# A change to a kernel

A Trainium2 kernel in Tile for eight cores. Each change is traced through the code before it is run; then its result is given, and at the end why.

## The reference

~~~python
import numpy as np
import jax
import jax.numpy as jnp
def _softmax(x, axis=-1):
    return jax.nn.softmax(x, axis=axis)
def _gelu(x):
    return jax.nn.gelu(x, approximate=True)
def _silu(x):
    return jax.nn.silu(x)
def _sigmoid(x):
    return jax.nn.sigmoid(x)
def _layernorm(x, axis=-1, eps=1e-5):
    m = jnp.mean(x, axis=axis, keepdims=True)
    v = jnp.var(x, axis=axis, keepdims=True)
    return (x - m) / jnp.sqrt(v + eps)
def _scatter_add(tgt, idx, src, axis=0):
    return tgt.at[idx].add(src)
def _segment_sum(src, seg, n):
    return jax.ops.segment_sum(src, seg, n)
kernel_name = 'mk_conv_seq_d1_conv_nchw256_4e88a3'
def setup_float32(seed: int = 0):
    np.random.seed(seed)
    _w = jnp.asarray
    def _rec_inputs():
        import jax
        import jax.numpy as jnp
        _gk = jax.random.key(0)
        x = -8.015e-05 + 0.9999 * jax.random.normal(jax.random.fold_in(_gk, 1), (32, 256, 80, 80), jnp.float32)
        return x
    x = _rec_inputs()
    def _L0_conv_setup():
        import jax, jax.numpy as jnp
        import numpy as np
        E = 4
        K = 2
        BN_EPS = 0.001
        def _silu(y):
            return y * jax.nn.sigmoid(y)
        def _bn_silu_nchw(y, g, b, m, v):
            scale = (g / jnp.sqrt(v + BN_EPS))[None, :, None, None]
            shift = (b - m * g / jnp.sqrt(v + BN_EPS))[None, :, None, None]
            return _silu(y * scale + shift)
        key = jax.random.key(0)
        ks = jax.random.split(key, 20)
        B, C1, C2, H, W = (32, 256, 256, 80, 80)
        c_ = C2 // 2
        s = 0.05
        return {'x': jax.random.normal(ks[0], (B, C1, H, W), jnp.float32), 'w1': jax.random.normal(ks[1], (c_, C1), jnp.float32) * s, 'bn1_g': jax.random.uniform(ks[2], (c_,), jnp.float32, 0.5, 1.5), 'bn1_b': jax.random.normal(ks[3], (c_,), jnp.float32) * s, 'bn1_m': jax.random.normal(ks[4], (c_,), jnp.float32) * s, 'bn1_v': jax.random.uniform(ks[5], (c_,), jnp.float32, 0.5, 1.5), 'router_w': jax.random.normal(ks[6], (E, c_), jnp.float32) * s, 'router_b': jax.random.normal(ks[7], (E,), jnp.float32) * s, 'ew': jax.random.normal(ks[8], (E, c_, c_, 3, 3), jnp.float32) * s, 'ebn_g': jax.random.uniform(ks[9], (E, c_), jnp.float32, 0.5, 1.5), 'ebn_b': jax.random.normal(ks[10], (E, c_), jnp.float32) * s, 'ebn_m': jax.random.normal(ks[11], (E, c_), jnp.float32) * s, 'ebn_v': jax.random.uniform(ks[12], (E, c_), jnp.float32, 0.5, 1.5), 'w3': jax.random.normal(ks[13], (C2, c_), jnp.float32) * s, 'bn3_g': jax.random.uniform(ks[14], (C2,), jnp.float32, 0.5, 1.5), 'bn3_b': jax.random.normal(ks[15], (C2,), jnp.float32) * s, 'bn3_m': jax.random.normal(ks[16], (C2,), jnp.float32) * s, 'bn3_v': jax.random.uniform(ks[17], (C2,), jnp.float32, 0.5, 1.5)}
    _L0_conv_all = _L0_conv_setup()
    _L0_conv_in = {k: v for k, v in _L0_conv_all.items() if k in ('w1', 'bn1_g', 'bn1_b', 'bn1_m', 'bn1_v', 'router_w', 'router_b', 'ew', 'ebn_g', 'ebn_b', 'ebn_m', 'ebn_v', 'w3', 'bn3_g', 'bn3_b', 'bn3_m', 'bn3_v', )}
    del _L0_conv_all
    return {
        "x": x,
        "L0_conv_w1": _L0_conv_in["w1"],
        "L0_conv_bn1_g": _L0_conv_in["bn1_g"],
        "L0_conv_bn1_b": _L0_conv_in["bn1_b"],
        "L0_conv_bn1_m": _L0_conv_in["bn1_m"],
        "L0_conv_bn1_v": _L0_conv_in["bn1_v"],
        "L0_conv_router_w": _L0_conv_in["router_w"],
        "L0_conv_router_b": _L0_conv_in["router_b"],
        "L0_conv_ew": _L0_conv_in["ew"],
        "L0_conv_ebn_g": _L0_conv_in["ebn_g"],
        "L0_conv_ebn_b": _L0_conv_in["ebn_b"],
        "L0_conv_ebn_m": _L0_conv_in["ebn_m"],
        "L0_conv_ebn_v": _L0_conv_in["ebn_v"],
        "L0_conv_w3": _L0_conv_in["w3"],
        "L0_conv_bn3_g": _L0_conv_in["bn3_g"],
        "L0_conv_bn3_b": _L0_conv_in["bn3_b"],
        "L0_conv_bn3_m": _L0_conv_in["bn3_m"],
        "L0_conv_bn3_v": _L0_conv_in["bn3_v"],
    }
def reference_float32(x, L0_conv_w1, L0_conv_bn1_g, L0_conv_bn1_b, L0_conv_bn1_m, L0_conv_bn1_v, L0_conv_router_w, L0_conv_router_b, L0_conv_ew, L0_conv_ebn_g, L0_conv_ebn_b, L0_conv_ebn_m, L0_conv_ebn_v, L0_conv_w3, L0_conv_bn3_g, L0_conv_bn3_b, L0_conv_bn3_m, L0_conv_bn3_v):
    import jax
    import jax.numpy as jnp
    def _L0_conv_ref(x, w1, bn1_g, bn1_b, bn1_m, bn1_v, router_w, router_b, ew, ebn_g, ebn_b, ebn_m, ebn_v, w3, bn3_g, bn3_b, bn3_m, bn3_v):
        import jax, jax.numpy as jnp
        import numpy as np
        E = 4
        K = 2
        BN_EPS = 0.001
        def _silu(y):
            return y * jax.nn.sigmoid(y)
        def _bn_silu_nchw(y, g, b, m, v):
            scale = (g / jnp.sqrt(v + BN_EPS))[None, :, None, None]
            shift = (b - m * g / jnp.sqrt(v + BN_EPS))[None, :, None, None]
            return _silu(y * scale + shift)
        B, C1, H, W = x.shape
        c_ = w1.shape[0]
        x_in = _bn_silu_nchw(jnp.einsum('bchw,oc->bohw', x, w1), bn1_g, bn1_b, bn1_m, bn1_v)
        tokens = x_in.transpose(0, 2, 3, 1).reshape(-1, c_)
        N = tokens.shape[0]
        logits = tokens @ router_w.T + router_b
        probs = jax.nn.softmax(logits, axis=-1)
        topw, topi = jax.lax.top_k(probs, K)
        topw = topw / jnp.sum(topw, axis=-1, keepdims=True)
        wd = jnp.zeros((N, E), tokens.dtype).at[jnp.arange(N)[:, None], topi].set(topw)
        center = ew[:, :, :, 1, 1]
        ye = jnp.einsum('nc,eoc->neo', tokens, center)
        inv = ebn_g / jnp.sqrt(ebn_v + BN_EPS)
        ye = _silu(ye * inv[None] + (ebn_b - ebn_m * inv)[None])
        out_moe = jnp.einsum('neo,ne->no', ye, wd)
        out_moe = out_moe.reshape(B, H, W, c_).transpose(0, 3, 1, 2)
        x_out = _bn_silu_nchw(jnp.einsum('bchw,oc->bohw', out_moe, w3), bn3_g, bn3_b, bn3_m, bn3_v)
        return x_out + x
    def _gn(v, G=32, eps=1e-5):
        B_, C_, H_, W_ = v.shape
        g = v.reshape(B_, G, C_ // G, H_, W_)
        m = jnp.mean(g, axis=(2, 3, 4), keepdims=True)
        s = jnp.var(g, axis=(2, 3, 4), keepdims=True)
        return ((g - m) / jnp.sqrt(s + eps)).reshape(v.shape)
    def _ln_c(v, eps=1e-6):
        m = jnp.mean(v, axis=1, keepdims=True)
        s = jnp.var(v, axis=1, keepdims=True)
        return (v - m) / jnp.sqrt(s + eps)
    def _ln_t(v, eps=1e-5):
        m = jnp.mean(v, axis=-1, keepdims=True)
        s = jnp.var(v, axis=-1, keepdims=True)
        return (v - m) / jnp.sqrt(s + eps)
    def _to_tokens(v):
        B_, C_, H_, W_ = v.shape
        return v.reshape(B_, C_, H_ * W_).transpose(0, 2, 1)
    def _from_tokens(t, like):
        B_, C_, H_, W_ = like.shape
        return t.transpose(0, 2, 1).reshape(B_, C_, H_, W_)
    x = _L0_conv_ref(x, L0_conv_w1, L0_conv_bn1_g, L0_conv_bn1_b, L0_conv_bn1_m, L0_conv_bn1_v, L0_conv_router_w, L0_conv_router_b, L0_conv_ew, L0_conv_ebn_g, L0_conv_ebn_b, L0_conv_ebn_m, L0_conv_ebn_v, L0_conv_w3, L0_conv_bn3_g, L0_conv_bn3_b, L0_conv_bn3_m, L0_conv_bn3_v)
    return x
_drawn_inputs = setup_float32
def setup_float32(seed=0):
    import zlib
    import numpy as np
    out = dict(_drawn_inputs(seed))
    spreads = {}
    factors = {'L0_conv_bn1_g': 3.337,
     'L0_conv_bn1_b': 8.0,
     'L0_conv_bn1_m': 8.0,
     'L0_conv_bn1_v': 4.463,
     'L0_conv_router_b': 6.003,
     'L0_conv_ebn_g': 4.929,
     'L0_conv_ebn_b': 8.0,
     'L0_conv_ebn_m': 7.935,
     'L0_conv_ebn_v': 8.0,
     'L0_conv_bn3_g': 4.229,
     'L0_conv_bn3_v': 7.827}
    for name, (base, spread) in spreads.items():
        noise = np.random.default_rng([zlib.crc32(name.encode()), seed]).standard_normal(out[name].shape)
        drawn = base * np.exp(spread * noise) if base else spread * noise
        out[name] = jnp.asarray(drawn.astype(out[name].dtype))
    for name, factor in factors.items():
        out[name] = (out[name] * factor).astype(out[name].dtype)
    return out
def setup_inputs():
    return {k: jnp.asarray(v).astype(jnp.bfloat16) for k, v in setup_float32(0).items()}
def reference(**inputs):
    out = reference_float32(**{k: v.astype(jnp.float32) for k, v in inputs.items()})
    return jax.tree.map(lambda v: v.astype(jnp.bfloat16), out)
~~~

## The kernel

This version passes the check below.

~~~python
from concourse import bass, mybir
from concourse.libnrt import PhysicalAddress, get_dma_mask_from_physical, logical_to_physical_core_id
from concourse.masks import make_identity
BF = mybir.dt.bfloat16
F32 = mybir.dt.float32
ALU = mybir.AluOpType
ACTF = mybir.ActivationFunctionType
AX = mybir.AxisListType
NB = 4
T = 800
H2 = 400
TT = 100
NT = T // TT
ROUNDS = 32
E = 4
EPS = 0.001
P0 = "L0_conv_"
def input_shard_spec():
    return {"x": (None, None, ("core_a", "core_b", "hbm"), None)}
def _pa(logical):
    return PhysicalAddress.from_phys(logical_to_physical_core_id(logical, 0))
def kernel(tc, ins, outs):
    nc = tc.nc
    out = outs[0]
    POOL = mybir.EngineType.Pool
    pid = nc.partition_id()
    is0 = pid == 0
    oo = out[:].rearrange("b (h c) y x -> b c h (y x)", h=2)
    xx = ins["x"][:].rearrange("b (h c) y x -> b c h (y x)", h=2)
    with (
        tc.sbuf_pool(name="const", bufs=1) as cp,
        tc.sbuf_pool(name="slots", bufs=1) as sp,
        tc.sbuf_pool(name="xin", bufs=4) as xp,
        tc.sbuf_pool(name="work", bufs=2) as wp,
        tc.sbuf_pool(name="fin", bufs=3) as fp,
        tc.sbuf_pool(name="route", bufs=2) as rp,
        tc.psum_pool(name="mm", bufs=3) as pp,
        tc.psum_pool(name="lg", bufs=2) as lp,
    ):
        ident = cp.tile([128, 128], BF, name="ident")
        make_identity(nc, ident[:])
        w1r = cp.tile([128, 256], BF, name="w1r")
        nc.sync.dma_start(out=w1r[:], in_=ins[P0 + "w1"][:])
        vec = cp.tile([28, 128], BF, name="vec")
        for i, n in enumerate(("bn1_g", "bn1_b", "bn1_m", "bn1_v")):
            nc.scalar.dma_start(out=vec[i:i + 1, :], in_=ins[P0 + n][:].unsqueeze(0))
        for i, n in enumerate(("ebn_g", "ebn_b", "ebn_m", "ebn_v")):
            nc.scalar.dma_start(out=vec[4 + 4 * i:8 + 4 * i, :], in_=ins[P0 + n][:])
        for i, n in enumerate(("bn3_g", "bn3_b", "bn3_m", "bn3_v")):
            nc.sync.dma_start(out=vec[20 + 2 * i:22 + 2 * i, :], in_=ins[P0 + n][:].rearrange("(h c) -> h c", h=2))
        rwr = cp.tile([4, 128], BF, name="rwr")
        nc.sync.dma_start(out=rwr[:], in_=ins[P0 + "router_w"][:])
        rbb = cp.tile([128, E], BF, name="rbb")
        nc.sync.dma_start(out=rbb[:], in_=ins[P0 + "router_b"][:].unsqueeze(0).to_broadcast([128, E]))
        ewr = cp.tile([128, E, 1152], BF, name="ewr")
        nc.scalar.dma_start(out=ewr[:], in_=ins[P0 + "ew"][:].rearrange("e o c a b -> o e (c a b)"))
        w3r = cp.tile([128, 2, 128], BF, name="w3r")
        nc.sync.dma_start(out=w3r[:], in_=ins[P0 + "w3"][:].rearrange("(h o) c -> o h c", h=2))
        def tr(dst, src, n, m):
            ps = lp.tile([128, 128], BF, name="tps", tag="lg")
            nc.tensor.transpose(ps[:m, :n], src, ident[:n, :n])
            nc.vector.tensor_copy(dst, ps[:m, :n])
        w1T = cp.tile([128, 2, 128], BF, name="w1T")
        for k in range(2):
            tr(w1T[:, k, :], w1r[:, k * 128:(k + 1) * 128], 128, 128)
        vt = cp.tile([128, 28], F32, name="vt")
        tr(vt[:], vec[:], 28, 128)
        rwT = cp.tile([128, E], BF, name="rwT")
        tr(rwT[:], rwr[:], 4, 128)
        ewc = cp.tile([128, E, 128], BF, name="ewc")
        nc.vector.tensor_copy(ewc[:], ewr[:].rearrange("o e (c k) -> o e c k", k=9)[:, :, :, 4])
        ewT = cp.tile([128, E, 128], BF, name="ewT")
        for e in range(E):
            tr(ewT[:, e, :], ewc[:, e, :], 128, 128)
        w3T = cp.tile([128, 2, 128], BF, name="w3T")
        for h in range(2):
            tr(w3T[:, h, :], w3r[:, h, :], 128, 128)
        sc = cp.tile([128, 7], F32, name="sc")
        sh = cp.tile([128, 7], F32, name="sh")
        var = cp.tile([128, 7], F32, name="var")
        for o, n, base in ((0, 1, 0), (1, 4, 4), (5, 2, 20)):
            nc.vector.tensor_scalar(out=var[:, o:o + n], in0=vt[:, base + 3 * n:base + 4 * n], scalar1=EPS, scalar2=None, op0=ALU.add)
        nc.scalar.activation(out=var[:], in_=var[:], func=ACTF.Sqrt)
        nc.vector.reciprocal(out=var[:], in_=var[:])
        for o, n, base in ((0, 1, 0), (1, 4, 4), (5, 2, 20)):
            s = slice(o, o + n)
            nc.vector.tensor_tensor(out=sc[:, s], in0=var[:, s], in1=vt[:, base:base + n], op=ALU.mult)
            nc.vector.tensor_tensor(out=sh[:, s], in0=sc[:, s], in1=vt[:, base + 2 * n:base + 3 * n], op=ALU.mult)
            nc.vector.tensor_tensor(out=sh[:, s], in0=vt[:, base + n:base + 2 * n], in1=sh[:, s], op=ALU.subtract)
        nc.vector.tensor_scalar(out=sc[:, 5:7], in0=sc[:, 5:7], scalar1=0.5, scalar2=None, op0=ALU.mult)
        rbt = cp.tile([128, NT, E], F32, name="rbt")
        for t in range(NT):
            nc.gpsimd.tensor_copy(rbt[:, t, :], rbb[:])
        tri = cp.tile([128, NT, E, E], F32, name="tri")
        nc.gpsimd.memset(tri[:], 0.0)
        for e in range(1, E):
            nc.gpsimd.memset(tri[:, :, e, 0:e], 1.0)
        slots = [sp.tile([128, 8, 2 * T], BF, name=f"slot{i}") for i in range(NB)]
        xts, xis, wds, yes, prs, fins = {}, {}, {}, {}, {}, {}
        def load(b):
            xts[b] = xt = xp.tile([128, 2, T], BF, name="xt")
            nc.sync.dma_start(out=xt[:], in_=xx[b])
        def conv(b):
            xt = xts[b]
            ps = pp.tile([128, 2, 512], F32, name="ps", tag="mm")
            for k in range(2):
                for j in range(2):
                    nc.tensor.matmul(ps[:, j, :H2], lhsT=w1T[:, k, :], rhs=xt[:, k, j * H2:(j + 1) * H2], start=(k == 0), stop=(k == 1))
            xis[b] = xi = wp.tile([128, T], BF, name="xi")
            nc.scalar.activation(out=xi[:].rearrange("p (j t) -> p j t", j=2), in_=ps[:, :, :H2], func=ACTF.Silu, scale=sc[:, 0:1], bias=sh[:, 0:1])
        def route(b):
            xi = xis[b]
            pl = lp.tile([128, NT, E], F32, name="pl", tag="lg")
            for t in range(NT):
                nc.tensor.matmul(pl[:TT, t, :], lhsT=xi[:, t * TT:(t + 1) * TT], rhs=rwT[:], start=True, stop=True)
            L = rp.tile([128, NT, E], F32, name="L")
            nc.vector.tensor_tensor(out=L[:TT], in0=pl[:TT], in1=rbt[:TT], op=ALU.add)
            lj = L[:TT].unsqueeze(2).to_broadcast([TT, NT, E, E])
            le = L[:TT].unsqueeze(3).to_broadcast([TT, NT, E, E])
            gt = rp.tile([128, NT, E, E], F32, name="gt")
            eq = rp.tile([128, NT, E, E], F32, name="eq")
            nc.vector.tensor_tensor(out=eq[:TT], in0=lj, in1=le, op=ALU.is_equal)
            nc.vector.tensor_tensor(out=gt[:TT], in0=lj, in1=le, op=ALU.is_gt)
            nc.vector.tensor_tensor(out=eq[:TT], in0=eq[:TT], in1=tri[:TT], op=ALU.mult)
            nc.vector.tensor_tensor(out=gt[:TT], in0=gt[:TT], in1=eq[:TT], op=ALU.add)
            rank = rp.tile([128, NT, E], F32, name="rank")
            nc.vector.tensor_reduce(out=rank[:TT], in_=gt[:TT], axis=AX.X, op=ALU.add)
            mask = rp.tile([128, NT, E], F32, name="mask")
            nc.vector.tensor_scalar(out=mask[:TT], in0=rank[:TT], scalar1=1.5, scalar2=None, op0=ALU.is_lt)
            ml = rp.tile([128, NT, E], F32, name="ml")
            nc.vector.tensor_tensor(out=ml[:TT], in0=mask[:TT], in1=L[:TT], op=ALU.mult)
            s2 = rp.tile([128, NT], F32, name="s2")
            nc.vector.tensor_reduce(out=s2[:TT], in_=ml[:TT], axis=AX.X, op=ALU.add)
            d = rp.tile([128, NT, E], F32, name="d")
            nc.vector.scalar_tensor_tensor(out=d[:TT], in0=s2[:TT].unsqueeze(2).to_broadcast([TT, NT, E]), scalar=-0.5, in1=L[:TT], op0=ALU.mult, op1=ALU.add)
            nc.scalar.activation(out=d[:TT], in_=d[:TT], func=ACTF.Tanh)
            wds[b] = wd = rp.tile([128, NT, E], BF, name="wd")
            nc.vector.scalar_tensor_tensor(out=wd[:TT], in0=d[:TT], scalar=1.0, in1=mask[:TT], op0=ALU.add, op1=ALU.mult)
        def expert(b, e):
            xi = xis[b]
            pe_ = pp.tile([128, 2, 512], F32, name="pe_", tag="mm")
            for j in range(2):
                nc.tensor.matmul(pe_[:, j, :H2], lhsT=ewT[:, e, :], rhs=xi[:, j * H2:(j + 1) * H2], start=True, stop=True)
            yes[b, e] = ye = wp.tile([128, T], BF, name="ye")
            nc.scalar.activation(out=ye[:].rearrange("p (j t) -> p j t", j=2), in_=pe_[:, :, :H2], func=ACTF.Silu, scale=sc[:, 1 + e:2 + e], bias=sh[:, 1 + e:2 + e])
        def weigh(b, e):
            if e == 0:
                prs[b] = wp.tile([128, E, T], BF, name="pr")
            wd, ye, pr = wds[b], yes[b, e], prs[b]
            pb = pp.tile([128, 2, 512], F32, name="pb", tag="mm")
            for t in range(NT):
                j, q = divmod(t, NT // 2)
                nc.tensor.matmul(pb[:, j, q * TT:(q + 1) * TT], lhsT=wd[:TT, t, e:e + 1].to_broadcast([TT, 128]), rhs=ident[:TT, :TT], start=True, stop=True)
            nc.vector.tensor_tensor(out=pr[:, e, :].rearrange("p (j t) -> p j t", j=2), in0=pb[:, :, :H2], in1=ye[:].rearrange("p (j t) -> p j t", j=2), op=ALU.mult)
        def last(b, h):
            if h == 0:
                fins[b] = fp.tile([128, 2, T], BF, name="fin")
            pr, fin, xt = prs[b], fins[b], xts[b]
            po = pp.tile([128, 2, 512], F32, name="po", tag="mm")
            for e in range(E):
                for j in range(2):
                    nc.tensor.matmul(po[:, j, :H2], lhsT=w3T[:, h, :], rhs=pr[:, e, j * H2:(j + 1) * H2], start=(e == 0), stop=(e == E - 1))
            so = wp.tile([128, T], BF, name="so")
            nc.scalar.activation(out=so[:].rearrange("p (j t) -> p j t", j=2), in_=po[:, :, :H2], func=ACTF.Silu, scale=sc[:, 5 + h:6 + h], bias=sh[:, 5 + h:6 + h])
            nc.vector.tensor_tensor(out=fin[:, h, :], in0=so[:], in1=xt[:, h, :], op=ALU.add)
        def compute(b):
            nxt = b + 1 < ROUNDS
            if b == 0:
                load(0)
                load(1)
                conv(0)
                route(0)
                expert(0, 0)
            if b + 2 < ROUNDS:
                load(b + 2)
            weigh(b, 0)
            expert(b, 1)
            if nxt:
                conv(b + 1)
            weigh(b, 1)
            expert(b, 2)
            if nxt:
                route(b + 1)
            weigh(b, 2)
            expert(b, 3)
            weigh(b, 3)
            if nxt:
                expert(b + 1, 0)
            last(b, 0)
            last(b, 1)
            return fins[b]
        with tc.collective(replica_groups=[list(range(8))], shared_outs=[s[:] for s in slots], sems=2 * NB) as cc:
            recv, ack = cc.sems[:NB], cc.sems[NB:]
            for b in range(ROUNDS):
                fin = compute(b)
                s = b % NB
                slot = slots[s]
                for arm in tc.SwitchCoreId([POOL], n=128):
                    r = arm.logical % 8
                    base = arm.logical - r
                    me = int(arm)
                    if r == 0:
                        if b == 0:
                            cc.wait_entry_barrier(synchronizes=[k[:] for k in slots])
                        total = 0
                        peers = []
                        free = 0xFFFF
                        for q in (4, 5, 6, 7, 1, 2, 3):
                            to = _pa(base + q)
                            mask = get_dma_mask_from_physical(me, to.phys)
                            total += bin(get_dma_mask_from_physical(to.phys, me)).count("1")
                            bit = 1 << ((mask & free).bit_length() - 1)
                            free &= ~bit
                            peers.append((to, bit))
                        if b >= NB:
                            to, bit = peers[0]
                            cc.remote_sem_update(ack[s], pid=to.pnc, routing_id=to.rid, dma_engine_mask=bit, release=[slot[:]])
                            cc.remote_dma_fused([
                                bass.RemoteDMATransfer(dma_engine_mask=bit, srcs=[], dsts=[bass.Dst(None, rid=to.rid, pnc=to.pnc, write_sem=ack[s].sem)])
                                for to, bit in peers[1:]
                            ])
                        cc.wait_inc(recv[s], total, acquire=[slot[:]])
                    else:
                        to = _pa(base)
                        mask = get_dma_mask_from_physical(me, to.phys)
                        if b >= NB:
                            cc.wait_inc(ack[s], 1, block_collective=True)
                        cc.remote_dma(slot[:, r], fin[:].rearrange("p h t -> p (h t)"), remote_sem=recv[s], pid=to.pnc, routing_id=to.rid, dma_engine_mask=mask)
                dst = oo[b].rearrange("c h (r t) -> c r h t", r=8)
                nc.sync.dma_start(out=dst[:, 0], in_=fin[:], cond=is0)
                for r in range(1, 8):
                    nc.sync.dma_start(out=dst[:, r], in_=slot[:, r].rearrange("c (h t) -> c h t", h=2), cond=is0)
~~~

## The check

Each version is built for the chip and then run in the instruction-level simulator with its race detector on. The run must end, and the outputs must be finite and agree with the reference within bounds. A version can fail by a data race, a semaphore race, a deadlock, NaN or inf, wrong values, a read of memory that it has not written, or a refusal by the build. The simulator fills memory that was never written with NaN and refuses most reads of bytes that still belong to an earlier tile. Tile gives a tile its slot at its first write; tiles of one tag take their slots in the order in which the code first writes them, while other ready work may be reordered; a deadlock over slots is found when the kernel is built.

## Change 1, to the kernel above

~~~diff
--- before.py
+++ after.py
@@ -11,12 +11,13 @@
 H2 = 400
 TT = 100
 NT = T // TT
+NX = 4
 ROUNDS = 32
 E = 4
 EPS = 0.001
 P0 = "L0_conv_"
 def input_shard_spec():
-    return {"x": (None, None, ("core_a", "core_b", "hbm"), None)}
+    return {}
 def _pa(logical):
     return PhysicalAddress.from_phys(logical_to_physical_core_id(logical, 0))
 def kernel(tc, ins, outs):
@@ -25,12 +26,13 @@
     POOL = mybir.EngineType.Pool
     pid = nc.partition_id()
     is0 = pid == 0
+    not0 = pid != 0
     oo = out[:].rearrange("b (h c) y x -> b c h (y x)", h=2)
     xx = ins["x"][:].rearrange("b (h c) y x -> b c h (y x)", h=2)
     with (
         tc.sbuf_pool(name="const", bufs=1) as cp,
         tc.sbuf_pool(name="slots", bufs=1) as sp,
-        tc.sbuf_pool(name="xin", bufs=4) as xp,
+        tc.sbuf_pool(name="xin", bufs=2) as xp,
         tc.sbuf_pool(name="work", bufs=2) as wp,
         tc.sbuf_pool(name="fin", bufs=3) as fp,
         tc.sbuf_pool(name="route", bufs=2) as rp,
@@ -95,18 +97,39 @@
         nc.gpsimd.memset(tri[:], 0.0)
         for e in range(1, E):
             nc.gpsimd.memset(tri[:, :, e, 0:e], 1.0)
+        xring = [sp.tile([128, 2, T], BF, name=f"xr{i}") for i in range(NX)]
         slots = [sp.tile([128, 8, 2 * T], BF, name=f"slot{i}") for i in range(NB)]
         xts, xis, wds, yes, prs, fins = {}, {}, {}, {}, {}, {}
         def load(b):
-            xts[b] = xt = xp.tile([128, 2, T], BF, name="xt")
-            nc.sync.dma_start(out=xt[:], in_=xx[b])
+            xts[b] = xt = xring[b % NX]
+            src = xx[b][:, :, bass.ds(pid * T, T)]
+            if b < NX:
+                nc.sync.dma_start(out=xt[:], in_=src)
+                return
+            nc.sync.dma_start(out=xt[:], in_=src, cond=not0)
+            xg = xp.tile([128, 2, T], BF, name="xg")
+            helper = 1 + b % 7
+            nc.sync.dma_start(out=xg[:], in_=xx[b][:, :, 0:T], cond=(pid == helper))
+            for arm in tc.SwitchCoreId([POOL], n=128):
+                r = arm.logical % 8
+                base = arm.logical - r
+                if r == 0:
+                    to = _pa(base + helper)
+                    bit = 1 << (get_dma_mask_from_physical(int(arm), to.phys).bit_length() - 1)
+                    n = bin(get_dma_mask_from_physical(to.phys, int(arm))).count("1")
+                    cc.remote_sem_update(xack, pid=to.pnc, routing_id=to.rid, dma_engine_mask=bit, release=[xt[:]])
+                    cc.wait_inc(xrecv[b % NX], n, acquire=[xt[:]])
+                elif r == helper:
+                    to = _pa(base)
+                    cc.wait_inc(xack, 1, block_collective=True)
+                    cc.remote_dma(xt[:].rearrange("p h t -> p (h t)"), xg[:].rearrange("p h t -> p (h t)"), remote_sem=xrecv[b % NX], pid=to.pnc, routing_id=to.rid, dma_engine_mask=get_dma_mask_from_physical(int(arm), to.phys))
         def conv(b):
             xt = xts[b]
             ps = pp.tile([128, 2, 512], F32, name="ps", tag="mm")
             for k in range(2):
                 for j in range(2):
                     nc.tensor.matmul(ps[:, j, :H2], lhsT=w1T[:, k, :], rhs=xt[:, k, j * H2:(j + 1) * H2], start=(k == 0), stop=(k == 1))
-            xis[b] = xi = wp.tile([128, T], BF, name="xi")
+            xis[b] = xi = fp.tile([128, T], BF, name="xi")
             nc.scalar.activation(out=xi[:].rearrange("p (j t) -> p j t", j=2), in_=ps[:, :, :H2], func=ACTF.Silu, scale=sc[:, 0:1], bias=sh[:, 0:1])
         def route(b):
             xi = xis[b]
@@ -163,70 +186,74 @@
             so = wp.tile([128, T], BF, name="so")
             nc.scalar.activation(out=so[:].rearrange("p (j t) -> p j t", j=2), in_=po[:, :, :H2], func=ACTF.Silu, scale=sc[:, 5 + h:6 + h], bias=sh[:, 5 + h:6 + h])
             nc.vector.tensor_tensor(out=fin[:, h, :], in0=so[:], in1=xt[:, h, :], op=ALU.add)
-        def compute(b):
-            nxt = b + 1 < ROUNDS
-            if b == 0:
-                load(0)
-                load(1)
-                conv(0)
-                route(0)
-                expert(0, 0)
-            if b + 2 < ROUNDS:
-                load(b + 2)
-            weigh(b, 0)
-            expert(b, 1)
-            if nxt:
-                conv(b + 1)
-            weigh(b, 1)
-            expert(b, 2)
-            if nxt:
-                route(b + 1)
-            weigh(b, 2)
-            expert(b, 3)
-            weigh(b, 3)
-            if nxt:
-                expert(b + 1, 0)
-            last(b, 0)
-            last(b, 1)
-            return fins[b]
-        with tc.collective(replica_groups=[list(range(8))], shared_outs=[s[:] for s in slots], sems=2 * NB) as cc:
-            recv, ack = cc.sems[:NB], cc.sems[NB:]
+        def send(b):
+            s = b % NB
+            slot, fin = slots[s], fins[b]
+            for arm in tc.SwitchCoreId([POOL], n=128):
+                r = arm.logical % 8
+                base = arm.logical - r
+                me = int(arm)
+                if r == 0:
+                    total = 0
+                    peers = []
+                    free = 0xFFFF
+                    for q in (4, 5, 6, 7, 1, 2, 3):
+                        to = _pa(base + q)
+                        mask = get_dma_mask_from_physical(me, to.phys)
+                        total += bin(get_dma_mask_from_physical(to.phys, me)).count("1")
+                        bit = 1 << ((mask & free).bit_length() - 1)
+                        free &= ~bit
+                        peers.append((to, bit))
+                    if b >= NB:
+                        to, bit = peers[0]
+                        cc.remote_sem_update(ack[s], pid=to.pnc, routing_id=to.rid, dma_engine_mask=bit, release=[slot[:]])
+                        cc.remote_dma_fused([
+                            bass.RemoteDMATransfer(dma_engine_mask=bit, srcs=[], dsts=[bass.Dst(None, rid=to.rid, pnc=to.pnc, write_sem=ack[s].sem)])
+                            for to, bit in peers[1:]
+                        ])
+                    cc.wait_inc(recv[s], total, acquire=[slot[:]])
+                else:
+                    to = _pa(base)
+                    mask = get_dma_mask_from_physical(me, to.phys)
+                    if b >= NB:
+                        cc.wait_inc(ack[s], 1, block_collective=True)
+                    cc.remote_dma(slot[:, r], fin[:].rearrange("p h t -> p (h t)"), remote_sem=recv[s], pid=to.pnc, routing_id=to.rid, dma_engine_mask=mask)
+            dst = oo[b].rearrange("c h (r t) -> c r h t", r=8)
+            nc.sync.dma_start(out=dst[:, 0], in_=fin[:], cond=is0)
+            for r in range(1, 8):
+                nc.sync.dma_start(out=dst[:, r], in_=slot[:, r].rearrange("c (h t) -> c h t", h=2), cond=is0)
+        with tc.collective(replica_groups=[list(range(8))], shared_outs=[s[:] for s in slots] + [x[:] for x in xring], sems=2 * NB + NX + 1) as cc:
+            recv, ack, xrecv, xack = cc.sems[:NB], cc.sems[NB:2 * NB], cc.sems[2 * NB:2 * NB + NX], cc.sems[2 * NB + NX]
+            for arm in tc.SwitchCoreId([POOL], n=128):
+                if arm.logical % 8 == 0:
+                    cc.wait_entry_barrier(synchronizes=[k[:] for k in slots])
+            for b in range(3):
+                load(b)
+            conv(0)
+            route(0)
+            expert(0, 0)
+            conv(1)
             for b in range(ROUNDS):
-                fin = compute(b)
-                s = b % NB
-                slot = slots[s]
-                for arm in tc.SwitchCoreId([POOL], n=128):
-                    r = arm.logical % 8
-                    base = arm.logical - r
-                    me = int(arm)
-                    if r == 0:
-                        if b == 0:
-                            cc.wait_entry_barrier(synchronizes=[k[:] for k in slots])
-                        total = 0
-                        peers = []
-                        free = 0xFFFF
-                        for q in (4, 5, 6, 7, 1, 2, 3):
-                            to = _pa(base + q)
-                            mask = get_dma_mask_from_physical(me, to.phys)
-                            total += bin(get_dma_mask_from_physical(to.phys, me)).count("1")
-                            bit = 1 << ((mask & free).bit_length() - 1)
-                            free &= ~bit
-                            peers.append((to, bit))
-                        if b >= NB:
-                            to, bit = peers[0]
-                            cc.remote_sem_update(ack[s], pid=to.pnc, routing_id=to.rid, dma_engine_mask=bit, release=[slot[:]])
-                            cc.remote_dma_fused([
-                                bass.RemoteDMATransfer(dma_engine_mask=bit, srcs=[], dsts=[bass.Dst(None, rid=to.rid, pnc=to.pnc, write_sem=ack[s].sem)])
-                                for to, bit in peers[1:]
-                            ])
-                        cc.wait_inc(recv[s], total, acquire=[slot[:]])
-                    else:
-                        to = _pa(base)
-                        mask = get_dma_mask_from_physical(me, to.phys)
-                        if b >= NB:
-                            cc.wait_inc(ack[s], 1, block_collective=True)
-                        cc.remote_dma(slot[:, r], fin[:].rearrange("p h t -> p (h t)"), remote_sem=recv[s], pid=to.pnc, routing_id=to.rid, dma_engine_mask=mask)
-                dst = oo[b].rearrange("c h (r t) -> c r h t", r=8)
-                nc.sync.dma_start(out=dst[:, 0], in_=fin[:], cond=is0)
-                for r in range(1, 8):
-                    nc.sync.dma_start(out=dst[:, r], in_=slot[:, r].rearrange("c (h t) -> c h t", h=2), cond=is0)
+                if b + 3 < ROUNDS:
+                    load(b + 3)
+                if b + 1 < ROUNDS:
+                    route(b + 1)
+                weigh(b, 0)
+                expert(b, 1)
+                if b:
+                    last(b - 1, 0)
+                weigh(b, 1)
+                expert(b, 2)
+                if b:
+                    last(b - 1, 1)
+                    send(b - 1)
+                weigh(b, 2)
+                expert(b, 3)
+                if b + 2 < ROUNDS:
+                    conv(b + 2)
+                weigh(b, 3)
+                if b + 1 < ROUNDS:
+                    expert(b + 1, 0)
+            last(ROUNDS - 1, 0)
+            last(ROUNDS - 1, 1)
+            send(ROUNDS - 1)
~~~

### Trace

1. The diff, in order.
   - `NX = 4` is added. `input_shard_spec` becomes empty, so `x` has its full 80 rows.
   - `not0` is added. Pool `xin` goes from 4 bufs to 2 and now holds tag `xg`.
   - `xring` adds four fixed tiles of 3200 bytes per partition in pool `slots`.
   - `load` slices `xx[b]` by `pid * T`. From `b = 4` on, core 0's part comes through a helper core, `xack` and `xrecv[b % NX]`.
   - `xi` moves from `wp` (2 bufs) to `fp` (3 bufs).
   - `compute` is dissolved into the main loop. `last` and the sending for image b-1 now run in trip b.
   - The collective gets `xring` as shared outputs and 13 semaphores. The entry barrier moves to the front.

2. Slice of `x`. Full `x` gives `xx[b]` the shape [128, 2, 6400]. `bass.ds(pid * T, T)` starts at 0, 800, ..., 5600 for cores 0 to 7, and 5600 + 800 = 6400, so the last core ends on the edge. The output split `(r t)` with `r=8` uses the same 800 positions per core. Shapes and bounds agree.

3. Space. `xin` falls from 12800 to 6400 bytes, `xring` adds 12800 and the third `xi` adds 1600, a growth of 8000 bytes. The slots take 102400, `work` 19200 (`ye`, `pr`, `so`), `fin` with `xi` 14400, `route` about 3.5 KB and constants about 15 KB. With 12800 and 6400 the sum is near 174 KB, against the roughly 208 KiB that the Trainium skill's SBUF page calls usable. PSUM is unchanged: 3 × 2 banks for `mm` and 2 for `lg`, eight in all.

4. Does a non-helper read an unwritten `xg`? The load has `cond=(pid == helper)`, and the only read is in the arm `elif r == helper`, with the same `helper = 1 + b % 7`. For b=4 both name core 5; for b=7 both name core 1. Core 0's `xt` skips the `not0` load and is filled by the remote write. Every core's bytes have a writer.

5. Semaphores of the new path. Core 0 raises `xack` on core `1 + b % 7` alone, so for b=4 to 10 the receivers are 5, 6, 7, 1, 2, 3, 4, and core 5 gets its second raise at b=11.
   - Can the raise for 11 meet the wait for 4? Core 0 executes `cc.wait_inc(xrecv[b % NX], n, acquire=[xt[:]])` for b=4 before it goes on to later loads, and that wait is met only by the helper's transfer, which follows the helper's `cc.wait_inc(xack, 1, ...)`. The raises are a round trip apart.
   - `xrecv[0]` takes b=4 from core 5, b=8 from core 2 and b=12 from core 6. Each sender is admitted only by core 0's raise after the preceding wait.
   - The indices are `recv` 0–3, `ack` 4–7, `xrecv` 8–11 and `xack` 12, which is 2·4 + 4 + 1 = 13.

6. The entry barrier names only `slots`. Can a helper write `xring` on core 0 too soon? It first waits for `xack`, and core 0 raises that with `release=[xt[:]]`, after the barrier and after the accesses to `xt` that precede it in the code. The permission comes from core 0 itself, so the missing names do not open a race.

7. Circular wait. In trip b core 0 does `load(b + 3)` and then `send(b - 1)`, and each helper has the same order. Core 0's `xrecv` wait needs the helper's `xg` load and the raise already sent. The helper's send needs `ack[s]` only when its image is at least 4, and that raise needs core 0's stores of the image four before. No cycle appears.

8. `xi` with three slots: `conv(b + 2)` comes after `expert(b, 3)`, the last reader of `xi` for b, so at most three are live. `pr` has two: `weigh(b, 0)` writes image b while `last(b - 1, ·)` still reads b-1, and image b+1 is first written one trip later, after both `last(b - 1, ·)`. `wd` has two: `route(b + 1)` precedes `weigh(b, 0)`, with `wds[b-1]` done in the preceding trip. These lifetimes fit.

9. Lifetime of `xring`. `load` sets `xts[b] = xt = xring[b % NX]`, a fixed buffer rather than a fresh tile. Readers of image n are `conv(n)` and `last(n, h)`, with `in1=xt[:, h, :]`. Is the distance of 4 enough with `last` a trip late?
   - Prologue: `load(0)`, `load(1)`, `load(2)` fill rings 0, 1, 2. `conv(0)` and `conv(1)` read 0 and 1.
   - Trip 0: `load(3)` fills ring 3; no `last` yet.
   - Trip 1: `load(4)` writes ring 4 % 4 = 0. Further down the same trip, `last(0, 0)` and `last(0, 1)` read `xts[0]`, which is ring 0.
   - The write stands before the read in the code, so Tile orders the read after the write. `last(0, ·)` adds the rows of image 4 where those of image 0 belong.

10. Does anything keep the older bytes? `xts[0]` and `xts[4]` name the same tile object, no copy is made, and `so` comes only from the expert path. On cores 1 to 7 the `cond=not0` load overwrites ring 0; on core 0 the helper's write lands before the acquiring wait ends. All eight cores have the same fault, and it is ordered rather than a race: Tile tracks these accesses on cores 1 to 7, and on core 0 the helper's write is ordered by `release=[xt[:]]` on the `xack` raise, the helper's wait for it and `acquire=[xt[:]]`.

11. A middle and a late trip. Trip 10: `load(13)` writes ring 1, then `last(9, ·)` reads ring 9 % 4 = 1, holding image 13. Trip 28: `load(31)` writes ring 3, then `last(27, ·)` reads ring 3. From trip 29 on `b + 3 < ROUNDS` is false, so images 28 to 31 are right. `conv` is not affected: `conv(b + 2)` reads ring (b+2) % 4, and its next overwrite, image b+6, comes at trip b+3.

12. Size of the error. The residual is drawn with spread about 1 and images are independent, so `x[n+4]` in place of `x[n]` is an error of order 1 in 28 of 32 images. The bytes are initialised and finite, so neither NaN nor an unwritten read arises.

13. Weighing. The semaphore exchange, space and the other lifetimes close. The ring reuse in step 9 is certain on every schedule, because the code order itself puts the overwrite first. The run should end, with finite outputs that miss the reference by the wrong residual.

Verdict before the run: it gives wrong values (chance of passing: 4 in 100).

### Result

The version gave wrong values.

~~~text
AssertionError: relative error 1.252544e+00 > 2e-2
assert 1.2525444353567756 < 0.02
~~~

## Trying a fix

Step 9 found it. Relative error 1.252544e+00 against 2e-2 fits a residual four images ahead in 28 of 32 images. With `NX = 4`, `load(b + 3)` overwrites the ring that `last(b - 1, h)` still needs; five rings separate the two and keep the load's early place.

~~~diff
--- before.py
+++ after.py
@@ -12,5 +12,5 @@
 TT = 100
 NT = T // TT
-NX = 4
+NX = 5
 ROUNDS = 32
 E = 4
~~~

Trip b now writes ring (b+3) % 5 while `last(b - 1, h)` reads (b-1) % 5, four apart and so different; the ring's previous reader, `last(b - 2, h)`, stands a trip earlier. The ring adds 3200 bytes, near 177 KB in all, and the semaphores become 14, sliced by `NX`. The helper path starts at image 5, and each raise still releases its ring. A semaphore race with five rings is the remaining risk, and it looks small. Chance of passing: 88 in 100.

The patched version passed the check.

The run confirms that five rings let the changed program pass in the simulator; the patched version was not run on a chip. It bears out the forecast that the risk of a semaphore race was small. The patch cures the fault and keeps the helper path and the late `last`, at 3200 bytes per partition. Moving `load(b + 3)` below `last(b - 1, 1)` would be another place, giving up that load's earlier start.

## Why change 1 failed

The rule comes from the code: a fixed ring has only code order to protect an old image, so the load that reuses a buffer must stand after its last reader. Before the change, `xt` was a new tile of pool `xin` for each image, and its slot was held until `last` had read it.

A chip would be harmed too, since the program itself asks for the wrong rows (not run).

The trace in hindsight. Step 9 decided it, and step 11's trips recount correctly.

Step 5 is false in "Core 0 executes `cc.wait_inc(xrecv[b % NX], n, acquire=[xt[:]])` for b=4 before it goes on to later loads". That call lacks `block_collective=True`, so it executes nothing itself and delays later accesses to that `xt`, not Pool's going on to later loads of other rings. What separates the raises for 4 and 11 is `release=[xt[:]]`: the raise for 11 follows `conv(7)` on `xring[3]`, which follows `conv(4)` in TensorE order, and `conv(4)` needs core 5's transfer.

Step 6 rests on the raise following the entry barrier. The patched version keeps that barrier and the exchange on `xack` and `xrecv`, now from image 5 on, so for the simulator the doubts of steps 5, 6 and 7 are settled.

To carry over. When per-image pool tiles become a fixed ring indexed by `b % NX` and a reader moves to a later trip, compare in code order the load that reuses the buffer with the last reader of the old image: here a load of b + 3 ahead of a read of b - 1 needs more than four buffers.
